# A change to a kernel

A Trainium2 kernel in Tile for eight cores. Each change is traced through the code before it is run; then its result is given, and at the end why.

## The inputs

From the reference program:

~~~python
kernel_name = 'mk_macaron_d1_jaxref_r8_800db0'
~~~

The reference program's inputs, by name, type and shape, before any split over the cores:

~~~text
L0_attn_x: bfloat16 [1, 2048, 128]
L0_attn_Wq: bfloat16 [128, 128]
L0_attn_Wk: bfloat16 [128, 128]
L0_attn_Wv: bfloat16 [128, 128]
L0_attn_Wo: bfloat16 [128, 128]
L0_attn_gn_weight: bfloat16 [128]
L0_attn_gn_bias: bfloat16 [128]
L0_ffn_Wqkv: bfloat16 [6, 128, 3072]
L0_ffn_q_scale: bfloat16 [6, 64]
L0_ffn_k_scale: bfloat16 [6, 64]
L0_ffn_Wo: bfloat16 [6, 1024, 128]
L0_ffn_ln_g: bfloat16 [6, 128]
L0_ffn_ln_b: bfloat16 [6, 128]
L0_ffn_W1: bfloat16 [6, 128, 682]
L0_ffn_b1: bfloat16 [6, 682]
L0_ffn_W2: bfloat16 [6, 341, 128]
L0_ffn_b2: bfloat16 [6, 128]
~~~

## The kernel

This version passes the check below.

~~~python
import math
from contextlib import ExitStack
import ml_dtypes
import numpy as np
import concourse.bass as bass
import concourse.tile as tile
from concourse import mybir
F32 = mybir.dt.float32
BF = mybir.dt.bfloat16
ALU = mybir.AluOpType
ACT = mybir.ActivationFunctionType
AX = mybir.AxisListType
DEP = 6
OWN = 256
TK = 288
TX = 289
LNEXP = "natural_log_exp_and_others"
NEG = -1.0e30
def input_shard_spec():
    return {}
def _consts():
    bf = ml_dtypes.bfloat16
    half = np.arange(0, 64, 2, dtype=np.float64)
    inv = 1.0 / 10000.0 ** (half / 64)
    t = np.arange(TK, dtype=np.float64)
    ph = t[None, :] * inv[:, None]
    base = (half + 0.4 * 64) / (1.4 * 64)
    power = (t - 144) / 16.0
    sc = base[:, None] ** power[None, :]
    tabs = np.stack([np.cos(ph) * sc, np.sin(ph) * sc, np.cos(ph) / sc, np.sin(ph) / sc], 0)
    tabs = np.tile(tabs, (1, 4, 1)).transpose(1, 0, 2)
    c = {"tabs": tabs.astype(bf)}
    p = np.arange(128)
    ident = np.eye(128)
    c["ident"] = ident.astype(bf)
    c["identf"] = ident.astype(np.float32)
    c["cm"] = (ident - 1.0 / 128).astype(np.float32)
    c["cmb"] = c["cm"].astype(bf)
    c["mean"] = np.full((128, 128), 1.0 / 128).astype(bf)
    d2 = np.zeros((128, 32))
    for cc in range(32):
        d2[64 * (cc % 2) : 64 * (cc % 2) + 64, cc] = 1
    c["d2"] = d2.astype(bf)
    e2 = np.zeros((128, 2, 128))
    for h in range(4):
        e2[32 * h, h % 2, 0:64] = 1
        e2[32 * h + 1, h % 2, 64:128] = 1
    c["e2"] = e2.astype(bf)
    oh = np.zeros((128, 2, 32))
    eb = np.zeros((128, 2, 2, 128))
    for k in range(2):
        for pp in range(128):
            oh[pp, k, 4 * k + pp // 32] = 1
            for g in range(4):
                eb[32 * g + 4 * k + pp // 32, k, g % 2, pp] = 1
    c["oh"] = oh.astype(bf)
    c["eb"] = eb.astype(bf)
    r = np.arange(32)[:, None]
    j = (np.arange(128) % 64)[None, :]
    mb = np.where((j >= r) & (j <= r + 32), 0.0, NEG)
    c["mb"] = np.tile(mb, (4, 1)).astype(bf)
    ohq = np.tile(np.eye(32), (4, 8))
    c["ohq"] = ohq.astype(bf)
    onesrow = np.zeros((8, 128, 2, 162))
    onesrow[:, ::32] = 1
    onesrow[0, :, 0, 0:33] = 0
    c["onesrow"] = onesrow.astype(bf)
    m0 = np.stack([np.tile(mb, (4, 1))] * 8)
    m0[0, :, 0:32] = NEG
    c["m0"] = m0.astype(bf)
    fl = np.ones((8, 128, 1))
    fl[0] = 0
    c["flag"] = fl.astype(np.float32)
    gam = 1.0 - np.exp(np.linspace(math.log(1 / 32.0), math.log(1 / 512.0), 8))
    hp = p // 16
    gp = gam[hp]
    s = np.arange(128)
    D = np.zeros((128, 2, 8, 128))
    for h in range(8):
        d0 = s[None, :] - s[:, None]
        D[:, 0, h] = np.where(d0 >= 0, gam[h] ** np.maximum(d0, 0), 0)
        D[:, 1, h] = gam[h] ** (d0 + 128)
    c["dec"] = D.astype(bf)
    c["qdec"] = (gp[:, None] ** (np.arange(256)[None, :] + 1)).astype(bf)
    c["kdec"] = np.stack([gam[None, hp] ** (255 - (s[:, None] + 128 * k)) for k in range(2)], 1).astype(bf)
    hm = np.zeros((128, 8))
    hm[p, hp] = 1
    c["hm"] = hm.astype(np.float32)
    c["b16"] = (hm @ hm.T / (2048.0 * 16.0)).astype(np.float32)
    c["hrow"] = np.broadcast_to(hm.T[None], (128, 8, 128)).astype(bf)
    rw = np.zeros((8, 128, 8))
    for rk in range(8):
        for r2 in range(rk):
            rw[rk, :, r2] = gp ** (256 * (rk - 1 - r2))
    c["rw"] = rw.astype(np.float32)
    return c
class K:
    def __init__(self, tc, ins, outs, es, pid, safe):
        self.tc, self.ins, self.outs, self.pid, self.safe = tc, ins, outs, pid, safe
        self.nc = tc.nc
        ep = es.enter_context
        self.cp = ep(tc.tile_pool(name="cp" + "s" * safe, bufs=1))
        self.wp = ep(tc.tile_pool(name="wp" + "s" * safe, bufs=1))
        self.wk = ep(tc.tile_pool(name="wk" + "s" * safe, bufs=1))
        self.w1 = ep(tc.tile_pool(name="w1" + "s" * safe, bufs=1))
        self.st = ep(tc.tile_pool(name="st" + "s" * safe, bufs=1))
        self.w2 = ep(tc.tile_pool(name="w2" + "s" * safe, bufs=2))
        self.pm = ep(tc.tile_pool(name="pm" + "s" * safe, bufs=2, space=bass.MemoryType.PSUM))
        self.psim = ep(tc.tile_pool(name="psim" + "s" * safe, bufs=1, space=bass.MemoryType.PSUM))
        self.pre = None
        self.gelus = []
    def px(self, s, shape, dt=F32):
        return self.pm.tile(shape, dt, name=f"px{s}", tag=f"px{s}")
    def sb(self, i, shape, dt=F32):
        return self.psim.tile(shape, dt, name=f"S{i}", tag=f"S{i}")
    def load_consts(self):
        nc, cp = self.nc, self.cp
        pid = self.pid
        C = _consts()
        self.c = {}
        ins = self.ins
        x = ins["L0_attn_x"]
        xr = x[0]
        self.xin = cp.tile([128, 3, 128], BF, name="xin")
        ho = ((pid + 7) % 8) * 256 + 223
        nc.sync.dma_start(out=self.xin[0:33, 0, :], in_=xr[bass.ds(ho, 33), :])
        for i in range(2):
            nc.sync.dma_start(out=self.xin[:, 1 + i, :], in_=xr[bass.ds(pid * 256 + 128 * i, 128), :])
        percore = ("m0", "flag", "rw", "onesrow")
        order = ["ident", "cm", "mean", "flag", "tabs", "oh", "eb", "mb", "ohq", "d2", "e2", "m0", "onesrow", "cmb"]
        if self.safe:
            order.append("identf")
        rest = [k for k in C if k not in order]
        def ld(k):
            a = C[k]
            dt = F32 if a.dtype == np.float32 else BF
            d = nc.inline_tensor(a, name=f"c{int(self.safe)}_{k}")
            if k in percore:
                t = cp.tile(list(a.shape[1:]), dt, name="k_" + k)
                nc.sync.dma_start(out=t[:], in_=d[bass.ds(pid, 1)].rearrange("o p ... -> (o p) ..."))
            else:
                t = cp.tile(list(a.shape), dt, name="k_" + k)
                nc.sync.dma_start(out=t[:], in_=d[:])
            self.c[k] = t
        for k in order:
            ld(k)
        rows = cp.tile([44, 128], BF, name="rows")
        q = nc.scalar
        q.dma_start(out=rows[0:6, :], in_=ins["L0_ffn_ln_g"][:, :])
        q.dma_start(out=rows[6:12, :], in_=ins["L0_ffn_ln_b"][:, :])
        q.dma_start(out=rows[12:18, :], in_=ins["L0_ffn_ln_b"][:, :])
        q.dma_start(out=rows[18:19, :], in_=ins["L0_attn_gn_weight"][:].rearrange("(o f) -> o f", o=1))
        q.dma_start(out=rows[19:20, :], in_=ins["L0_attn_gn_bias"][:].rearrange("(o f) -> o f", o=1))
        for r in range(4):
            q.dma_start(out=rows[20:26, 32 * r : 32 * r + 32], in_=ins["L0_ffn_q_scale"][:, 0:32])
            q.dma_start(out=rows[26:32, 32 * r : 32 * r + 32], in_=ins["L0_ffn_q_scale"][:, 32:64])
            q.dma_start(out=rows[32:38, 32 * r : 32 * r + 32], in_=ins["L0_ffn_k_scale"][:, 0:32])
            q.dma_start(out=rows[38:44, 32 * r : 32 * r + 32], in_=ins["L0_ffn_k_scale"][:, 32:64])
        b2r = cp.tile([65, 2, 128], BF, name="b2r")
        b1r = cp.tile([65, 2, 2, 342], BF, name="b1r")
        nc.gpsimd.memset(b1r[:], 0.0)
        for l in range(DEP):
            pp = 32 * (l % 3)
            q.dma_start(
                out=b1r[pp : pp + 1, l // 3, :, 0:341], in_=ins["L0_ffn_b1"][l : l + 1, :].rearrange("o (t c) -> o t c", t=2)
            )
            q.dma_start(out=b2r[pp : pp + 1, l // 3, :], in_=ins["L0_ffn_b2"][l : l + 1, :])
        self.rest = [(ld, k) for k in rest]
        self.rows, self.b1r, self.b2r = rows, b1r, b2r
        self.eps = cp.tile([128, 1], F32, name="eps")
        nc.vector.memset(self.eps[:], 1e-5)
        self.seen = cp.tile([128, 256], F32, name="seen")
        nc.gpsimd.memset(self.seen[:], 0.0)
        self.ones1 = cp.tile([128, 1], F32, name="ones1")
        nc.vector.memset(self.ones1[:], 1.0)
        self.lnb = cp.tile([128, 1], F32, name="lnb")
        nc.vector.memset(self.lnb[:], 10.0 * math.log(2.0))
    def small_params(self):
        nc, cp = self.nc, self.cp
        ps = self.px(0, [128, 64], BF)
        nc.tensor.transpose(ps[:, 0:44], self.rows[:], self.c["ident"][0:44, 0:44])
        self.col = cp.tile([128, 44], F32, name="col")
        nc.vector.tensor_copy(self.col[:], ps[:, 0:44])
        self.lnbb = cp.tile([128, 6], BF, name="lnbb")
        nc.vector.tensor_copy(self.lnbb[:], ps[:, 6:12])
    def load_w(self, l):
        nc, ins = self.nc, self.ins
        W = {}
        W["qk"] = self.wp.tile([128, 2048], BF, name=f"wqk{l}")
        raw = self.st.tile([128, 2048], BF, name="wqkr", tag="wqkr")
        nc.sync.dma_start(out=raw[:], in_=ins["L0_ffn_Wqkv"][l, :, 0:2048])
        src = raw[:].rearrange("p (a h t d) -> p t a h d", a=8, h=4, t=2)
        dst = W["qk"][:].rearrange("p (a t h d) -> p t a h d", a=8, t=2, h=4)
        for t in range(2):
            eng = nc.gpsimd if l else nc.vector
            eng.tensor_copy(dst[:, t], src[:, t])
        W["v"] = self.st.tile([128, 1024], BF, name="wv", tag="wv")
        nc.sync.dma_start(out=W["v"][:], in_=ins["L0_ffn_Wqkv"][l, :, 2048:3072])
        W["o"] = self.st.tile([128, 8, 128], BF, name="wo", tag="wo")
        nc.sync.dma_start(out=W["o"][:], in_=ins["L0_ffn_Wo"][l].rearrange("(c p) f -> p c f", p=128))
        W["w1"] = self.wp.tile([128, 2, 342], BF, name=f"w1{l}")
        nc.gpsimd.memset(W["w1"][:, :, 341:342], 0.0)
        nc.sync.dma_start(out=W["w1"][:, :, 0:341], in_=ins["L0_ffn_W1"][l].rearrange("p (t c) -> p t c", t=2))
        W["w2"] = self.wp.tile([114, 3, 128], BF, name=f"w2{l}")
        nc.gpsimd.memset(W["w2"][:, 2, :], 0.0)
        nc.sync.dma_start(out=W["w2"][:, 0:2, :], in_=ins["L0_ffn_W2"][l, 0:228, :].rearrange("(c p) f -> p c f", p=114))
        nc.sync.dma_start(out=W["w2"][0:113, 2, :], in_=ins["L0_ffn_W2"][l, 228:341, :])
        return W
    def tables(self, l, W):
        nc = self.nc
        tabs = self.c["tabs"]
        t8 = self.wp.tile([128, 2, 2, 2, TK], BF, name=f"t8{l}")
        for k in range(2):
            ca, sb_ = 20 + 12 * k + l, 26 + 12 * k + l
            for i, (tab, col, neg) in enumerate(((0, ca, 1.0), (1, sb_, -1.0), (0, sb_, 1.0), (1, ca, 1.0))):
                nc.gpsimd.tensor_scalar(
                    t8[:, k, i % 2, i // 2, :], tabs[:, 2 * k + tab, :], self.col[:, col : col + 1], neg, ALU.mult, ALU.mult
                )
        W["t8"] = t8
    def prep_a(self, l, W, late=None):
        nc = self.nc
        pt = self.px(1, [128, 1024], BF)
        for p in range(8):
            nc.tensor.transpose(pt[:, 128 * p : 128 * p + 128], W["v"][:, 128 * p : 128 * p + 128], self.c["ident"][:])
        wvt = self.w1.tile([128, 1024], BF, name="wvt", tag="wvt")
        e = [nc.scalar.activation(wvt[:], pt[:], ACT.Copy)]
        b0 = 32 * (l % 3)
        one = self.c["onesrow"][b0 : b0 + 1, 1, 0:1]
        for u in range(2):
            pl = self.px(u, [128, 342])
            o, br = pl[b0 : b0 + 1, :], self.b1r[b0 : b0 + 1, l // 3, u, :]
            nc.tensor.matmul(
                o, lhsT=self.lnbb[:, l : l + 1], rhs=W["w1"][:, u, :], start=True, stop=False, tile_position=(0, b0),
                skip_group_check=True,
            )
            nc.tensor.matmul(o, lhsT=one, rhs=br, start=False, stop=True, tile_position=(b0, b0), skip_group_check=True)
            e.append(nc.scalar.activation(br, o, ACT.Copy))
        if late is not None:
            for i in e:
                self.after(i, late)
        i = (nc.gpsimd if l else nc.vector).tensor_scalar(W["w1"][:], W["w1"][:], self.col[:, l : l + 1], None, ALU.mult)
        if l:
            self.after(i, self.came)
        W["vt"] = wvt
    def prep_b(self, l, W, late=None):
        nc = self.nc
        wvt = W["vt"]
        M = self.wp.tile([128, 16, 128], BF, name=f"M{l}")
        for half in range(2):
            for e in range(2):
                pmm = self.px(e, [128, 512])
                for i in range(4):
                    p = 4 * half + i
                    mm = nc.tensor.matmul(
                        pmm[:, 128 * i : 128 * i + 128],
                        lhsT=wvt[64 * e : 64 * e + 64, 128 * p : 128 * p + 128],
                        rhs=W["o"][64 * e : 64 * e + 64, p, :],
                        start=True, stop=True, tile_position=(64 * e, 0),
                    )
                    if late is not None:
                        self.after(mm, self.w2mm)
                dst = M[:].rearrange("p (a b) f -> p b a f", b=2)[:, e, 4 * half : 4 * half + 4, :]
                src = pmm[:].rearrange("p (a f) -> p a f", f=128)
                if e and late is None:
                    nc.vector.tensor_copy(dst, src)
                else:
                    i = nc.scalar.activation(dst, src, ACT.Copy)
                    if late is not None:
                        self.after(i, late)
        W["M"] = M
    def lnexp(self):
        if self.pre is not None and not self.gelus:
            return
        i = self.nc.scalar.preload_act_table_set(LNEXP)
        for g in self.gelus:
            self.after(i, g)
        self.pre, self.gelus = i, []
    def after(self, i, j):
        self.tc.add_manual_dep(
            i.ins, j.ins.name, mybir.DependencyInfo(mybir.DependencyClass.NoSync, mybir.DependencyReason.DATA), reason="order"
        )
    def sync(self, i, j):
        self.tc.add_manual_dep(
            i.ins, j.ins.name, mybir.DependencyInfo(mybir.DependencyClass.Sync, mybir.DependencyReason.DATA), reason="group"
        )
    def tact(self, *a, **k):
        i = self.nc.scalar.activation(*a, **k)
        if self.pre is not None:
            self.after(i, self.pre)
        return i
    def ln_rstd(self, s, xc, n, rstd):
        nc = self.nc
        sq = self.wk.tile([128, TX], BF, name="lnsq", tag=f"lnsq{s}")
        nc.scalar.activation(sq[:, 0:n], xc[:, 0:n], ACT.Square)
        var = self.px(s, [128, n])
        nc.tensor.matmul(var[:], lhsT=self.c["mean"][:], rhs=sq[:, 0:n], start=True, stop=True)
        self.tact(var[:], var[:], ACT.Ln, bias=self.eps[:])
        return self.tact(rstd[:, 0:n], var[:], ACT.Exp, scale=-0.5)
    def ln_full(self, s, x, dst):
        nc = self.nc
        n = x.shape[1]
        xc = self.px(s, [128, n])
        nc.tensor.matmul(xc[:], lhsT=self.c["cm"][:], rhs=x, start=True, stop=True)
        rstd = self.w1.tile([128, TX], F32, name="rstd", tag=f"rstd{s}")
        self.ln_rstd(s, xc, n, rstd)
        nc.vector.tensor_tensor(dst, xc[:], rstd[:, 0:n], ALU.mult)
    NK = (160, 128)
    K0 = (0, 160)
    XH = (34, 2)
    def attn(self, W):
        nc, c = self.nc, self.c
        X = self.X
        wq = W["qk"][:].rearrange("p (k g t m) -> p k g t m", k=2, g=4, t=2)
        t8 = W["t8"]
        xs = self.w2.tile([128, TK], BF, name="xs", tag="xs")
        KR = self.wk.tile([128, 2, 4, TK], BF, name="KR", tag="KR")
        d = [dict(), dict()]
        banks = {(0, 1): ("S0", "S1", "S2"), (1, 1): ("S3", "px1"), (1, 0): ("S0", "S1"), (0, 0): ("S2", "S3")}
        def shift(s):
            n, k0 = self.NK[s], self.K0[s]
            nc.vector.tensor_copy(xs[0:64, k0 : k0 + n], X[s][0:64, 2 : 2 + n])
            nc.vector.tensor_copy(xs[64:128, k0 : k0 + n], X[s][64:128, 1 : 1 + n])
        def keysT(s):
            px = self.px(s, [128, 2, 128], BF)
            for i in range(4):
                nc.tensor.transpose(
                    px[64 * (i % 2) : 64 * (i % 2) + 64, i // 2, :], xs[:, 128 * s + 32 * i : 128 * s + 32 * i + 64], c["ident"][:],
                    tile_position=(0, 64 * (i % 2)),
                )
            Xw = self.wk.tile([128, 2, 128], BF, name="Xw", tag=f"Xw{s}")
            nc.vector.tensor_copy(Xw[:], px[:])
            d[s]["Xw"] = Xw
        def span(s, k):
            return (self.K0[s], self.NK[s]) if k else (32 + 128 * s, 128)
        def proj(s, k):
            p0, n = span(s, k)
            qb = self.wk.tile([128, 8, n], BF, name="qb", tag=f"qb{s}{k}")
            sq = self.wk.tile([128, 8, n], BF, name="sq", tag=f"sq{s}{k}")
            if k:
                d[s]["ss"] = self.px(s, [128, self.NK[s]])
            per = 512 // n
            for b, tag in enumerate(banks[s, k]):
                cs = list(range(per * b, min(8, per * b + per)))
                ps = (self.pm if tag[0] == "p" else self.psim).tile([128, len(cs), n], F32, name=tag, tag=tag)
                for j, cc in enumerate(cs):
                    nc.tensor.matmul(ps[:, j, :], lhsT=wq[:, k, cc % 4, cc // 4], rhs=xs[:, p0 : p0 + n], start=True, stop=True)
                nc.scalar.activation(qb[:, cs[0] : cs[-1] + 1, :], ps[:], ACT.Copy)
            d[s]["qb", k], d[s]["sq", k] = qb, sq
        def squares(s, k):
            p0, n = span(s, k)
            qb, sq, ss = d[s]["qb", k], d[s]["sq", k], d[s]["ss"]
            for t in range(2):
                sl = slice(4 * t, 4 * t + 4)
                if k:
                    nc.scalar.activation(sq[:, sl, :], qb[:, sl, :], ACT.Square)
                else:
                    (nc.vector if s else nc.gpsimd).tensor_tensor(sq[:, sl, :], qb[:, sl, :], qb[:, sl, :], ALU.mult)
                for g in range(4):
                    o = self.NK[s] - n
                    mm = nc.tensor.matmul(
                        ss[32 * g : 32 * g + 32, o : o + n], lhsT=c["oh"][:, k, :], rhs=sq[:, 4 * t + g, :],
                        start=(k == 1 and t == 0), stop=(k == 0 and t == 1), tile_position=(0, 32 * g), skip_group_check=True,
                    )
                    if s == 0 and k == 0:
                        self.after(mm, d[1]["pb", 0])
        def rot(s, k):
            p0, n = span(s, k)
            qb = d[s]["qb", k][:].rearrange("p (t g) n -> p t g n", t=2)
            if k:
                ma = KR[:, :, :, p0 : p0 + n]
            else:
                QR = self.wk.tile([128, 2, 4, 128], BF, name="QR", tag=f"QR{s}")
                d[s]["QR"] = QR
                ma = QR[:]
            mb = self.w1.tile([128, 2, 4, n], BF, name="mb", tag=f"mb{s}{k}")
            shp = [128, 2, 4, n]
            nc.vector.tensor_tensor(ma, qb, t8[:, k, 0, :, p0 : p0 + n].unsqueeze(2).to_broadcast(shp), ALU.mult)
            nc.vector.tensor_tensor(mb[:], qb[:, ::-1], t8[:, k, 1, :, p0 : p0 + n].unsqueeze(2).to_broadcast(shp), ALU.mult)
            e0 = nc.vector if s == 0 and k == 0 else nc.gpsimd
            e1 = nc.gpsimd if s == 0 and k == 1 else nc.vector
            for t, eng in ((0, e0), (1, e1)):
                eng.tensor_tensor(ma[:, t], ma[:, t], mb[:, t], ALU.add)
            d[s]["ma", k] = ma
        def rnorm(s, ks):
            n = self.NK[s]
            sc = self.w2.tile([128, n], F32, name="ssc", tag=f"ssc{s}")
            nc.vector.tensor_scalar(sc[:], d[s]["ss"][:], 1e-24, None, ALU.max)
            self.tact(sc[:], sc[:], ACT.Ln, scale=float(2.0**20))
            rT = self.w2.tile([128, n], BF, name="rT", tag=f"rT{s}")
            self.tact(rT[:], sc[:], ACT.Exp, scale=-0.5, bias=self.lnb[:])
            for k in ks:
                d[s]["rT", k] = rT
        def norm(s, k):
            p0, n = span(s, k)
            o = self.NK[s] - n
            rT, ma = d[s]["rT", k], d[s]["ma", k]
            bcs = self.wk.tile([128, 4, n], BF, name="bcs", tag=f"bcs{s}{k}")
            pb = [self.px(s, [128, 2, n]) for _ in range(2)]
            for j in range(2):
                for b in range(2):
                    r = slice(64 * b, 64 * b + 64)
                    d[s]["pb", k] = nc.tensor.matmul(
                        pb[b][:, j, :], lhsT=c["eb"][r, k, j, :], rhs=rT[r, o : o + n], start=True, stop=True,
                        tile_position=(64 * b, 0),
                    )
            for b in range(2):
                nc.scalar.activation(bcs[:, 2 * b : 2 * b + 2, :], pb[b][:], ACT.Copy)
            nc.vector.tensor_tensor(ma, ma, bcs[:].unsqueeze(1).to_broadcast([128, 2, 4, n]), ALU.mult)
        def sim(s):
            S = [self.sb(h, [128, 256]) for h in range(4)]
            for wi in range(2):
                for h in range(4):
                    r = slice(32 * h, 32 * h + 32)
                    i = nc.tensor.matmul(
                        S[h][:, 128 * wi : 128 * wi + 128], lhsT=c["m0" if s == 0 and wi == 0 else "mb"][r, :], rhs=c["ohq"][r, 0:128],
                        start=(wi == 0), stop=False, tile_position=(32 * h, 0), skip_group_check=True,
                    )
                    if "exp" in d[1 - s]:
                        self.sync(i, d[1 - s]["exp"])
            d[s]["S"] = S
        def sim2(s, wi, behind=None):
            QR, S = d[s]["QR"], d[s]["S"]
            for wi in (wi,):
                for g in range(4):
                    for t in range(2):
                        for par in range(2):
                            i = 2 * wi + par
                            for h in range(4):
                                r = slice(32 * h, 32 * h + 32)
                                o = 128 * wi + 32 * g
                                kk = 128 * s + 32 * i
                                mm = nc.tensor.matmul(
                                    S[h][64 * par : 64 * par + 64, o : o + 32],
                                    lhsT=KR[r, t, g, kk : kk + 64], rhs=QR[r, t, g, 32 * i : 32 * i + 32],
                                    start=False, stop=(t == 1), tile_position=(32 * h, 64 * par), skip_group_check=True,
                                )
                                if behind is not None:
                                    self.after(mm, behind)
                                    behind = None
            return mm
        def soft(s):
            S = d[s]["S"]
            P = self.wk.tile([128, 4, 256], BF, name="P", tag=f"P{s}")
            den = self.px(s, [128, 256])
            for h in range(4):
                e = self.tact(P[:, h, :], self.less_max(s, S[h]) if self.safe else S[h][:], ACT.Exp, scale=8.0)
            d[s]["exp"] = e
            for h in range(4):
                i = nc.tensor.matmul(
                    den[32 * h : 32 * h + 32, :], lhsT=c["d2"][:], rhs=P[:, h, :], start=True, stop=True, tile_position=(0, 32 * h)
                )
                self.sync(i, e)
            d[s]["den"] = i
            ld = self.wk.tile([128, 256], F32, name="ld", tag=f"ld{s}")
            self.tact(ld[:], den[:], ACT.Ln)
            rd = self.wk.tile([128, 256], BF, name="rd", tag=f"rd{s}")
            d[s]["rdi"] = self.tact(rd[:], ld[:], ACT.Exp, scale=-1.0)
            nc.gpsimd.tensor_tensor(ld[:], ld[:], ld[:], ALU.mult)
            nc.gpsimd.tensor_tensor(self.seen[:], self.seen[:], ld[:], ALU.add)
            d[s].update(P=P, rd=rd)
        def spread(s, behind=None):
            rd = d[s]["rd"]
            pd = [self.px(s, [128, 2, 256]) for _ in range(2)]
            for i in range(2):
                for h2 in range(2):
                    r = slice(64 * h2, 64 * h2 + 64)
                    mm = nc.tensor.matmul(
                        pd[h2][:, i, :], lhsT=c["e2"][r, i, :], rhs=rd[r, :], start=True, stop=True, tile_position=(64 * h2, 0)
                    )
                    if behind is not None:
                        self.after(mm, behind)
                        behind = None
            d[s].update(pd=pd, spread=mm)
            return mm
        def pnorm(s):
            P, pd = d[s]["P"], d[s]["pd"]
            for h2 in range(2):
                nc.vector.tensor_tensor(P[:, 2 * h2 : 2 * h2 + 2, :], P[:, 2 * h2 : 2 * h2 + 2, :], pd[h2][:], ALU.mult)
        def pv(s):
            P, Xw = d[s]["P"], d[s]["Xw"]
            U = self.wk.tile([128, 4, 4, 4, 32], BF, name="U", tag=f"U{s}")
            for wi in range(2):
                for par in range(2):
                    r = slice(64 * par, 64 * par + 64)
                    pu = self.sb(2 * wi + par, [128, 4, 128])
                    mm = nc.tensor.matmul(
                        pu[:], lhsT=Xw[r, wi, :], rhs=P[r, :, 128 * wi : 128 * wi + 128], start=True, stop=True,
                        tile_position=(64 * par, 0),
                    )
                    if s:
                        self.after(mm, d[0]["den"])
                    dst = U[:, 2 * wi + par].rearrange("p h g q -> p h (g q)")
                    if par:
                        nc.vector.tensor_copy(dst, pu[:])
                    else:
                        self.uevac = nc.scalar.activation(dst, pu[:], ACT.Copy)
                        if s and wi:
                            self.after(self.uevac, d[0]["rdi"])
            d[s]["U"] = U
        def mout(s):
            U = d[s]["U"]
            po = self.px(s, [128, 4, 32])
            for g in range(4):
                for h in range(4):
                    mm = nc.tensor.matmul(
                        po[:], lhsT=W["M"][:, 4 * g + h, :], rhs=U[:, :, h, g, :],
                        start=(h == 0 and g == 0), stop=(h == 3 and g == 3),
                    )
                    if s:
                        self.after(mm, d[0]["spread"])
            own = X[s][:, self.XH[s] : self.XH[s] + 128]
            nc.vector.tensor_tensor(own, po[:].rearrange("p a b -> p (a b)"), own, ALU.add)
        shift(0)
        proj(0, 1)
        shift(1)
        proj(1, 1)
        squares(0, 1)
        rot(0, 1)
        proj(1, 0)
        rnorm(0, (1,))
        squares(1, 1)
        rot(1, 1)
        squares(1, 0)
        rnorm(1, (0, 1))
        norm(0, 1)
        proj(0, 0)
        rot(1, 0)
        norm(1, 1)
        norm(1, 0)
        keysT(1)
        squares(0, 0)
        sim(1)
        sim2(1, 0)
        sim2(1, 1)
        rnorm(0, (0,))
        rot(0, 0)
        norm(0, 0)
        keysT(0)
        soft(1)
        sim(0)
        sim2(0, 1, spread(1, sim2(0, 0)))
        pnorm(1)
        soft(0)
        pv(1)
        spread(0)
        pnorm(0)
        pv(0)
        mout(1)
        self.recv()
        mout(0)
        nc.vector.tensor_copy(X[1][:, 0:2], X[0][:, 160:162])
    def recv(self):
        nc = self.nc
        hg = self.w2.tile([128, 8, 34], F32, name="hg", tag="hg")
        self.gather(hg, self.X[1][:, 96:130])
        src = hg[:, bass.ds((self.pid + 7) % 8, 1), :].rearrange("p o f -> p (o f)")
        self.came = nc.gpsimd.tensor_scalar(self.X[0][:, 0:34], src, self.c["flag"][:], None, ALU.mult)
    def ffn(self, W, l):
        nc, c, X = self.nc, self.c, self.X
        d = [None] * 4
        last = []
        def head(s):
            n = self.XH[s] + 127
            xs = self.w2.tile([128, n], BF, name="xs2", tag=f"xs2{s}")
            i0 = nc.vector.tensor_copy(xs[0:64, :], X[s][0:64, 1 : 1 + n])
            i1 = nc.vector.tensor_copy(xs[64:128, :], X[s][64:128, 0:n])
            if last:
                self.after(i0, last[0])
            last[:] = [i1]
            xc = self.px(s, [128, n])
            nc.tensor.matmul(xc[:], lhsT=c["cmb"][:], rhs=xs[:], start=True, stop=True)
            rstd = self.w1.tile([128, TX], F32, name="rstd", tag=f"rstd{s}")
            d[s + 2] = self.ln_rstd(s, xc, n, rstd)
            xn = self.wk.tile([128, n], BF, name="xn", tag=f"xn{s}")
            nc.vector.tensor_tensor(xn[:], xc[:], rstd[:, 0:n], ALU.mult)
            d[s] = xn
        def tail(s):
            n = self.XH[s] + 127
            xn = d[s]
            b0 = 32 * (l % 3)
            hh = self.wk.tile([114, 3, n], BF, name="hh", tag=f"hh{s}")
            pp = [None, None]
            for u in (1, 0):
                pp[u] = self.sb(2 * s + u, [114, 3, n])
                for i in range(3):
                    nc.tensor.matmul(
                        pp[u][:, i, :], lhsT=self.b1r[b0 : b0 + 1, l // 3, u, 114 * i : 114 * i + 114],
                        rhs=c["onesrow"][b0 : b0 + 1, s, 0:n], start=(i == 0), stop=False, tile_position=(b0, 0), skip_group_check=True,
                    )
            for u in (1, 0):
                for i in range(3):
                    nc.tensor.matmul(
                        pp[u][:, i, :], lhsT=W["w1"][:, u, 114 * i : 114 * i + 114], rhs=xn[:], start=False, stop=(i == 2),
                        skip_group_check=True,
                    )
            po = self.px(s, [128, n])
            nc.tensor.matmul(
                po[:], lhsT=self.b2r[b0 : b0 + 1, l // 3, :], rhs=c["onesrow"][b0 : b0 + 1, s, 0:n], start=True, stop=False,
                tile_position=(b0, 0), skip_group_check=True,
            )
            ge = self.wk.tile([114, 3, n], BF, name="ge", tag=f"ge{s}")
            gi = nc.scalar.activation(ge[:], pp[1][:], ACT.Gelu)
            for i in d[2:]:
                self.after(gi, i)
            self.gelus.append(gi)
            nc.vector.tensor_tensor(hh[:], pp[0][:], ge[:], ALU.mult)
            for i in range(3):
                self.w2mm = nc.tensor.matmul(po[:], lhsT=W["w2"][:, i, :], rhs=hh[:, i, :], start=False, stop=(i == 2), skip_group_check=True)
            xx = X[s][:, 1 : 1 + n]
            nc.vector.tensor_tensor(xx, po[:], xx, ALU.add)
        head(0)
        head(1)
        tail(0)
        tail(1)
    def retention(self, z, x1):
        nc, c, cp = self.nc, self.c, self.cp
        wt = self.wt
        qT = cp.tile([128, 256], BF, name="r_qT")
        kT = cp.tile([128, 256], BF, name="r_kT")
        pq = self.px(0, [128, 512])
        nc.tensor.matmul(pq[:, 0:256], lhsT=wt[:, 0, :], rhs=z[:], start=True, stop=True)
        nc.tensor.matmul(pq[:, 256:512], lhsT=wt[:, 1, :], rhs=z[:], start=True, stop=True)
        nc.scalar.activation(qT[:], pq[:, 0:256], ACT.Copy)
        nc.vector.tensor_copy(kT[:], pq[:, 256:512])
        kn = cp.tile([128, 2, 128], BF, name="r_kn")
        vn = cp.tile([128, 2, 128], BF, name="r_vn")
        for s in range(2):
            pk = self.px(1, [128, 256])
            nc.tensor.matmul(pk[:], lhsT=z[:, 128 * s : 128 * s + 128], rhs=wt[:, 1:3, :], start=True, stop=True)
            nc.vector.tensor_tensor(kn[:, s, :], pk[:, 0:128], c["kdec"][:, s, :], ALU.mult)
            nc.scalar.activation(vn[:, s, :], pk[:, 128:256], ACT.Copy)
        pS = self.px(0, [128, 128])
        for s in range(2):
            nc.tensor.matmul(pS[:], lhsT=kn[:, s, :], rhs=vn[:, s, :], start=(s == 0), stop=(s == 1))
        hmb = c["hm"][:].unsqueeze(2).to_broadcast([128, 8, 16])
        Sm = cp.tile([128, 8, 16], F32, name="r_Sm")
        nc.vector.tensor_tensor(Sm[:], pS[:].rearrange("p (h e) -> p h e", e=16), hmb, ALU.mult)
        Sl = cp.tile([128, 16], F32, name="r_Sl")
        nc.vector.tensor_reduce(Sl[:], Sm[:].rearrange("p h e -> p e h"), AX.X, ALU.add)
        Sg = cp.tile([128, 8, 16], F32, name="r_Sg")
        self.gather(Sg, Sl[:])
        vm = self.wk.tile([128, 2, 8, 128], BF, name="r_vm", tag="U0")
        for s in range(2):
            nc.vector.tensor_tensor(vm[:, s], c["hrow"][:], vn[:, s, :].unsqueeze(1).to_broadcast([128, 8, 128]), ALU.mult)
        qm = self.wk.tile([128, 8, 256], BF, name="r_qm", tag="U1")
        for h in range(8):
            nc.vector.tensor_scalar(qm[:, h, :], qT[:], c["hm"][:, h : h + 1], None, ALU.mult)
        py = self.psim.tile([128, 256], F32, name="py", tag="S0")
        A = [self.wk.tile([128, 8, 128], BF, name=f"r_A{i}", tag=("qb00", "qb10", "qb11")[i]) for i in range(3)]
        combos = [(0, 0, 0), (0, 1, 1), (1, 1, 0)]
        for i, (s, t, d) in enumerate(combos):
            for hh in range(2):
                pa = self.px(hh, [128, 512])
                nc.tensor.matmul(
                    pa[:], lhsT=kT[:, 128 * s : 128 * s + 128], rhs=qm[:, 4 * hh : 4 * hh + 4, 128 * t : 128 * t + 128],
                    start=True, stop=True,
                )
                nc.vector.tensor_tensor(
                    A[i][:, 4 * hh : 4 * hh + 4, :], pa[:].rearrange("p (h t) -> p h t", t=128),
                    c["dec"][:, d, 4 * hh : 4 * hh + 4, :], ALU.mult,
                )
        Sw = cp.tile([128, 8, 16], F32, name="r_Sw")
        nc.vector.tensor_tensor(Sw[:], Sg[:], c["rw"][:].unsqueeze(2).to_broadcast([128, 8, 16]), ALU.mult)
        Si = cp.tile([128, 16], F32, name="r_Si")
        nc.vector.tensor_reduce(Si[:], Sw[:].rearrange("p r e -> p e r"), AX.X, ALU.add)
        Sb = cp.tile([128, 8, 16], BF, name="r_Sb")
        nc.vector.tensor_tensor(Sb[:], hmb, Si[:].unsqueeze(1).to_broadcast([128, 8, 16]), ALU.mult)
        qd = cp.tile([128, 256], BF, name="r_qd")
        nc.vector.tensor_tensor(qd[:], qT[:], c["qdec"][:], ALU.mult)
        nc.tensor.matmul(py[:], lhsT=Sb[:].rearrange("p h e -> p (h e)"), rhs=qd[:], start=True, stop=False, skip_group_check=True)
        for i, (s, t, d) in enumerate(combos):
            for h in range(8):
                nc.tensor.matmul(
                    py[:, 128 * t : 128 * t + 128], lhsT=vm[:, s, h, :], rhs=A[i][:, h, :], start=False,
                    stop=(i == 2 and h == 7), skip_group_check=True,
                )
        y = cp.tile([128, 256], F32, name="r_y")
        ys = cp.tile([128, 256], F32, name="r_ys")
        st = cp.tile([128, 2], F32, name="r_st")
        nc.scalar.activation(y[:], py[:], ACT.Copy, accum_out=st[:, 0:1])
        nc.scalar.activation(ys[:], py[:], ACT.Square, accum_out=st[:, 1:2])
        sg = cp.tile([128, 8, 2], F32, name="r_sg")
        self.gather(sg, st[:])
        s2 = cp.tile([128, 2], F32, name="r_s2")
        nc.vector.tensor_reduce(s2[:], sg[:].rearrange("p r e -> p e r"), AX.X, ALU.add)
        pz = self.px(0, [128, 2])
        nc.tensor.matmul(pz[:], lhsT=c["b16"][:], rhs=s2[:], start=True, stop=True)
        mv = cp.tile([128, 8], F32, name="r_mv")
        nc.vector.tensor_copy(mv[:, 0:2], pz[:])
        nc.vector.tensor_tensor(mv[:, 2:3], mv[:, 0:1], mv[:, 0:1], ALU.mult)
        nc.vector.tensor_tensor(mv[:, 3:4], mv[:, 1:2], mv[:, 2:3], ALU.subtract)
        self.tact(mv[:, 4:5], mv[:, 3:4], ACT.Ln, bias=self.eps[:])
        self.tact(mv[:, 5:6], mv[:, 4:5], ACT.Exp, scale=-0.5)
        nc.vector.tensor_tensor(mv[:, 6:7], mv[:, 5:6], self.col[:, 18:19], ALU.mult)
        nc.vector.tensor_tensor(mv[:, 7:8], mv[:, 0:1], mv[:, 6:7], ALU.mult)
        nb = cp.tile([128, 1], F32, name="r_nb")
        nc.vector.tensor_tensor(nb[:], self.col[:, 19:20], mv[:, 7:8], ALU.subtract)
        yn = cp.tile([128, 256], BF, name="r_yn")
        nc.vector.tensor_scalar(yn[:], y[:], mv[:, 6:7], nb[:], ALU.mult, ALU.add)
        pr = self.px(1, [128, 256])
        nc.tensor.matmul(pr[:], lhsT=wt[:, 3, :], rhs=yn[:], start=True, stop=True)
        nc.vector.tensor_tensor(x1[:, 33:TX], pr[:], x1[:, 33:TX], ALU.add)
    def gather(self, dst, src):
        with self.tc.collective(replica_groups=[list(range(8))], shared_outs=[dst[:]], sems=1) as cc:
            (recv,) = cc.sems
            cc.remote_dma_broadcast_einops(dst[:], src, remote_sem=recv, repeat="R p f -> S p R f")
            cc.wait_inc(recv, 16, acquire=[dst[:]])
    def stack(self, Ws, first):
        for l in range(DEP):
            if first and l + 1 < DEP:
                Ws.append(self.load_w(l + 1))
            self.lnexp()
            if first and l == 0:
                self.tables(0, Ws[0])
            self.attn(Ws[l])
            if first and l + 1 < DEP:
                self.tables(l + 1, Ws[l + 1])
            if first and l == 1:
                self.late_loads()
            if first and l + 1 < DEP:
                self.prep_a(l + 1, Ws[l + 1], self.uevac)
            self.ffn(Ws[l], l)
            if first and l + 1 < DEP:
                self.lnexp()
                self.prep_b(l + 1, Ws[l + 1], self.pre)
    def split(self, x):
        nc = self.nc
        nc.vector.tensor_copy(self.X[0][:, 1:162], x[:, 0:161])
        nc.vector.tensor_copy(self.X[1][:, 1:130], x[:, 160:TX])
    def halo(self, x):
        nc = self.nc
        hg = self.w2.tile([128, 8, 33], F32, name="hg33", tag="hg")
        snd = self.w2.tile([128, 33], F32, name="snd33", tag="snd")
        nc.vector.tensor_copy(snd[:], x[:, TX - 33 : TX])
        self.gather(hg, snd[:])
        src = hg[:, bass.ds((self.pid + 7) % 8, 1), :].rearrange("p o f -> p (o f)")
        nc.vector.tensor_scalar(x[:, 0:33], src, self.c["flag"][:], None, ALU.mult)
    def less_max(self, s, S):
        nc = self.nc
        idf = self.c["identf"]
        a = self.wk.tile([128, 256], F32, name="sfa", tag="sfa")
        nc.vector.tensor_copy(a[:], S[:])
        for wi in range(2):
            cs = slice(128 * wi, 128 * wi + 128)
            pt = self.px(s, [128, 128])
            nc.tensor.transpose(pt[:], a[:, cs], idf[:])
            m = self.wk.tile([128, 2], F32, name="sfm", tag="sfm")
            nc.vector.tensor_reduce(m[:], pt[:].rearrange("c (w k) -> c w k", w=2), AX.X, ALU.max)
            mw = self.wk.tile([128, 2, 64], F32, name="sfw", tag="sfw")
            nc.vector.tensor_copy(mw[:], m[:].unsqueeze(2).to_broadcast([128, 2, 64]))
            pm = self.px(s, [128, 128])
            nc.tensor.transpose(pm[:], mw[:].rearrange("c w k -> c (w k)"), idf[:])
            nc.vector.tensor_tensor(a[:, cs], a[:, cs], pm[:], ALU.subtract)
        return a[:]
    def late_loads(self):
        nc, cp = self.nc, self.cp
        for f, k in self.rest:
            f(k)
        wr = cp.tile([128, 4, 128], BF, name="wr")
        for i, k in enumerate("qkvo"):
            nc.sync.dma_start(out=wr[:, i, :], in_=self.ins["L0_attn_W" + k][:, :])
        pw = self.px(0, [128, 4, 128], BF)
        for i in range(4):
            nc.tensor.transpose(pw[:, i, :], wr[:, i, :], self.c["ident"][:])
        self.wt = cp.tile([128, 4, 128], BF, name="wt")
        nc.vector.tensor_copy(self.wt[:], pw[:])
    def merge(self, x0):
        nc = self.nc
        for i in range(2):
            o = x0[:, 33 + 128 * i : 161 + 128 * i]
            nc.vector.scalar_tensor_tensor(o, self.X[i][:, self.XH[i] : self.XH[i] + 128], 0.5, o, ALU.mult, ALU.add)
    def run(self, flag):
        nc, cp = self.nc, self.cp
        self.load_consts()
        c = self.c
        Ws = [self.load_w(0)]
        self.small_params()
        x0 = cp.tile([128, TX], F32, name="x0")
        x = cp.tile([128, TX], F32, name="x")
        self.X = [cp.tile([128, 34 + 128], F32, name="xA"), cp.tile([128, 2 + 128], F32, name="xB")]
        for t in self.X:
            nc.gpsimd.memset(t[:], 0.0)
        px = self.px(0, [128, 512], BF)
        nc.tensor.transpose(px[:, 0:33], self.xin[0:33, 0, :], c["ident"][0:33, 0:33])
        for i in range(2):
            nc.tensor.transpose(px[:, 64 + 128 * i : 192 + 128 * i], self.xin[:, 1 + i, :], c["ident"][:])
        nc.vector.tensor_copy(x0[:, 0:33], px[:, 0:33])
        nc.vector.tensor_copy(x0[:, 33:TX], px[:, 64:320])
        self.lnexp()
        self.ln_full(0, x0[:], x[:])
        nc.vector.tensor_scalar(x[:, 0:33], x[:, 0:33], c["flag"][:], None, ALU.mult)
        self.split(x)
        self.prep_a(0, Ws[0])
        self.prep_b(0, Ws[0])
        self.stack(Ws, True)
        self.merge(x0)
        self.lnexp()
        z = cp.tile([128, 256], BF, name="z")
        self.ln_full(1, x0[:, 33:TX], z[:])
        self.retention(z, x0)
        self.halo(x0)
        self.ln_full(0, x0[:], x[:])
        self.split(x)
        self.stack(Ws, False)
        self.merge(x0)
        pf = self.px(0, [128, 2, 128])
        for i in range(2):
            nc.tensor.transpose(pf[:, i, :], x0[:, 33 + 128 * i : 161 + 128 * i], c["identf"][:])
        yo = cp.tile([128, 257], BF, name="yo")
        top = cp.tile([128, 1], F32, name="top")
        nc.vector.tensor_scalar(self.seen[:], self.seen[:], 1600.0, None, ALU.is_le)
        nc.vector.tensor_reduce(top[:], self.seen[:], AX.X, ALU.min)
        nc.vector.tensor_scalar(yo[:, 256:257], top[:], -1.0, 1.0, ALU.mult, ALU.add)
        nc.vector.tensor_copy(yo[:, 0:256], pf[:].rearrange("p a b -> p (a b)"))
        yg = cp.tile([128, 8, 257], BF, name="yg")
        self.gather(yg, yo[:])
        out = self.outs[0][0].rearrange("(r i p) f -> i p r f", r=8, i=2)
        for i, q in enumerate((nc.sync, nc.scalar)):
            q.dma_start(out=out[i], in_=yg[:, :, 128 * i : 128 * i + 128])
        if self.safe:
            return
        bad = cp.tile([128, 1], F32, name="bad")
        nc.vector.tensor_reduce(bad[:], yg[:, :, 256:257].rearrange("p r o -> p (r o)"), AX.X, ALU.add)
        pb = self.px(0, [1, 1])
        nc.tensor.matmul(pb[:], lhsT=bad[:], rhs=self.ones1[:], start=True, stop=True)
        nc.vector.tensor_scalar(flag[:], pb[:], 0.0, None, ALU.is_gt)
def kernel(tc, ins, outs):
    nc = tc.nc
    pid = nc.partition_id()
    with ExitStack() as keep:
        pool = keep.enter_context(tc.tile_pool(name="keep", bufs=1))
        flag = pool.tile([1, 1], mybir.dt.int32, name="flag")
        with ExitStack() as es:
            K(tc, ins, outs, es, pid, False).run(flag)
        again = nc.values_load(flag[0:1, 0:1], min_val=0, max_val=1)
        with tc.If(again > 0):
            with ExitStack() as es:
                K(tc, ins, outs, es, pid, True).run(None)
~~~

## The check

Each version is built for the chip and then run in the instruction-level simulator with its race detector on. The run must end, and the outputs must be finite and agree with the reference within bounds. A version can fail by a data race, a semaphore race, a deadlock, NaN or inf, wrong values, a read of memory that it has not written, or a refusal by the build. The simulator fills memory that was never written with NaN and refuses most reads of bytes that still belong to an earlier tile. Tile gives a tile its slot at its first write; tiles of one tag take their slots in the order in which the code first writes them, while other ready work may be reordered; a deadlock over slots is found when the kernel is built.

## Change 1, to the kernel above

~~~diff
--- before.py
+++ after.py
@@ -107,7 +107,7 @@
         self.w2 = ep(tc.tile_pool(name="w2" + "s" * safe, bufs=2))
         self.pm = ep(tc.tile_pool(name="pm" + "s" * safe, bufs=2, space=bass.MemoryType.PSUM))
         self.psim = ep(tc.tile_pool(name="psim" + "s" * safe, bufs=1, space=bass.MemoryType.PSUM))
-        self.pre = None
+        self.pre = self.add1 = None
         self.gelus = []
     def px(self, s, shape, dt=F32):
         return self.pm.tile(shape, dt, name=f"px{s}", tag=f"px{s}")
@@ -319,7 +319,9 @@
         def shift(s):
             n, k0 = self.NK[s], self.K0[s]
             nc.vector.tensor_copy(xs[0:64, k0 : k0 + n], X[s][0:64, 2 : 2 + n])
-            nc.vector.tensor_copy(xs[64:128, k0 : k0 + n], X[s][64:128, 1 : 1 + n])
+            i = nc.vector.tensor_copy(xs[64:128, k0 : k0 + n], X[s][64:128, 1 : 1 + n])
+            if s == 0 and self.add1 is not None:
+                self.after(self.add1, i)
         def keysT(s):
             px = self.px(s, [128, 2, 128], BF)
             for i in range(4):
@@ -328,7 +330,7 @@
                     tile_position=(0, 64 * (i % 2)),
                 )
             Xw = self.wk.tile([128, 2, 128], BF, name="Xw", tag=f"Xw{s}")
-            nc.vector.tensor_copy(Xw[:], px[:])
+            d[s]["Xwi"] = nc.vector.tensor_copy(Xw[:], px[:])
             d[s]["Xw"] = Xw
         def span(s, k):
             return (self.K0[s], self.NK[s]) if k else (32 + 128 * s, 128)
@@ -344,7 +346,10 @@
                 ps = (self.pm if tag[0] == "p" else self.psim).tile([128, len(cs), n], F32, name=tag, tag=tag)
                 for j, cc in enumerate(cs):
                     nc.tensor.matmul(ps[:, j, :], lhsT=wq[:, k, cc % 4, cc // 4], rhs=xs[:, p0 : p0 + n], start=True, stop=True)
-                nc.scalar.activation(qb[:, cs[0] : cs[-1] + 1, :], ps[:], ACT.Copy)
+                if (s, k, b) == (0, 1, 1):
+                    nc.vector.tensor_copy(qb[:, cs[0] : cs[-1] + 1, :], ps[:])
+                else:
+                    nc.scalar.activation(qb[:, cs[0] : cs[-1] + 1, :], ps[:], ACT.Copy)
             d[s]["qb", k], d[s]["sq", k] = qb, sq
         def squares(s, k):
             p0, n = span(s, k)
@@ -354,7 +359,7 @@
                 if k:
                     nc.scalar.activation(sq[:, sl, :], qb[:, sl, :], ACT.Square)
                 else:
-                    (nc.vector if s else nc.gpsimd).tensor_tensor(sq[:, sl, :], qb[:, sl, :], qb[:, sl, :], ALU.mult)
+                    (nc.vector if s or t else nc.gpsimd).tensor_tensor(sq[:, sl, :], qb[:, sl, :], qb[:, sl, :], ALU.mult)
                 for g in range(4):
                     o = self.NK[s] - n
                     mm = nc.tensor.matmul(
@@ -384,7 +389,10 @@
         def rnorm(s, ks):
             n = self.NK[s]
             sc = self.w2.tile([128, n], F32, name="ssc", tag=f"ssc{s}")
-            nc.vector.tensor_scalar(sc[:], d[s]["ss"][:], 1e-24, None, ALU.max)
+            i = nc.vector.tensor_scalar(sc[:], d[s]["ss"][:], 1e-24, None, ALU.max)
+            if (s, ks) == (0, (0,)):
+                self.after(d[1]["nq"], i)
+                self.after(d[1]["Xwi"], i)
             self.tact(sc[:], sc[:], ACT.Ln, scale=float(2.0**20))
             rT = self.w2.tile([128, n], BF, name="rT", tag=f"rT{s}")
             self.tact(rT[:], sc[:], ACT.Exp, scale=-0.5, bias=self.lnb[:])
@@ -405,7 +413,7 @@
                     )
             for b in range(2):
                 nc.scalar.activation(bcs[:, 2 * b : 2 * b + 2, :], pb[b][:], ACT.Copy)
-            nc.vector.tensor_tensor(ma, ma, bcs[:].unsqueeze(1).to_broadcast([128, 2, 4, n]), ALU.mult)
+            d[s]["nq"] = nc.vector.tensor_tensor(ma, ma, bcs[:].unsqueeze(1).to_broadcast([128, 2, 4, n]), ALU.mult)
         def sim(s):
             S = [self.sb(h, [128, 256]) for h in range(4)]
             for wi in range(2):
@@ -483,7 +491,7 @@
                 for par in range(2):
                     r = slice(64 * par, 64 * par + 64)
                     pu = self.sb(2 * wi + par, [128, 4, 128])
-                    mm = nc.tensor.matmul(
+                    d[s]["pv"] = mm = nc.tensor.matmul(
                         pu[:], lhsT=Xw[r, wi, :], rhs=P[r, :, 128 * wi : 128 * wi + 128], start=True, stop=True,
                         tile_position=(64 * par, 0),
                     )
@@ -494,7 +502,7 @@
                         nc.vector.tensor_copy(dst, pu[:])
                     else:
                         self.uevac = nc.scalar.activation(dst, pu[:], ACT.Copy)
-                        if s and wi:
+                        if s:
                             self.after(self.uevac, d[0]["rdi"])
             d[s]["U"] = U
         def mout(s):
@@ -507,7 +515,7 @@
                         start=(h == 0 and g == 0), stop=(h == 3 and g == 3),
                     )
                     if s:
-                        self.after(mm, d[0]["spread"])
+                        self.after(mm, d[0]["spread"] if g < 2 else d[0]["pv"])
             own = X[s][:, self.XH[s] : self.XH[s] + 128]
             nc.vector.tensor_tensor(own, po[:].rearrange("p a b -> p (a b)"), own, ALU.add)
         shift(0)
@@ -538,7 +546,8 @@
         keysT(0)
         soft(1)
         sim(0)
-        sim2(0, 1, spread(1, sim2(0, 0)))
+        sim2(0, 0)
+        spread(1, sim2(0, 1))
         pnorm(1)
         soft(0)
         pv(1)
@@ -607,7 +616,7 @@
             for i in range(3):
                 self.w2mm = nc.tensor.matmul(po[:], lhsT=W["w2"][:, i, :], rhs=hh[:, i, :], start=False, stop=(i == 2), skip_group_check=True)
             xx = X[s][:, 1 : 1 + n]
-            nc.vector.tensor_tensor(xx, po[:], xx, ALU.add)
+            self.add1 = nc.vector.tensor_tensor(xx, po[:], xx, ALU.add)
         head(0)
         head(1)
         tail(0)
~~~

### Trace

1. The diff, hunk by hunk.
 - `__init__`: `self.add1` starts as None, once per `K` object.
 - `shift`: the second `xs` copy is kept as `i`. For s == 0, `self.after(self.add1, i)` is called if `add1` exists. It touches `X[0]` and tag `xs`.
 - `keysT`: the `Xw` copy is kept as `d[s]["Xwi"]`.
 - `proj`: for (0, 1, 1), bank S1, the evacuation moves from ScalarE to VectorE.
 - `squares`: for s == 0, k == 0, t == 1 the square moves from GpSimd to VectorE.
 - `rnorm`: for (0, (0,)), `nq` and `Xwi` of half 1 are put after the `ss` clamp.
 - `norm`: the final multiply is kept as `nq`.
 - `pv`: the matmul is kept as `d[s]["pv"]`; both ScalarE evacuations of half 1 follow `rdi` of half 0.
 - `mout`: for half 1, g = 0,1 follow `spread` of half 0, and g = 2,3 follow its last `pv`.
 - Call order: `spread(1)` follows all of `sim2(0, 1)` instead of `sim2(0, 0)`, and `sim2(0, 1)` loses its `behind`.
 - `tail`: the X add is kept as `self.add1`.

2. Direction of the edges. `after(self, i, j)` calls `add_manual_dep(i.ins, j.ins.name, ...)`. Existing uses such as `self.after(gi, i)` over `d[2:]` and `self.after(i, g)` in `lnexp` make the first argument follow the second. So `self.after(self.add1, i)` makes the stored FFN add, written earlier in the code, follow a later copy. The edge is NoSync, and both instructions are on VectorE. It constrains the order in which they are scheduled.

3. `proj` on VectorE. `nc.vector.tensor_copy(qb[:, cs[0] : cs[-1] + 1, :], ps[:])` with n = 160 has per = 3, so b = 1 covers cs = 3,4,5. The source is fp32 PSUM [128,3,160], 1920 bytes, within one 2 KiB bank. The destination is bf16 in SBUF. The Trainium skill's PSUM page lets VectorE read PSUM in any dtype. The copy has one tensor input, and the three matmuls write `ps` before it. This closes.

4. `squares(0, 0)`, t = 1, on VectorE: `sq[:, 4:8]` from `qb[:, 4:8]`, both inputs the same SBUF view starting at partition 0, so one quadrant. Its writer is `proj(0, 0)`, whose evacuations stay on ScalarE. GpSimd and VectorE write disjoint t slices of `sq00`. This closes.

5. `rnorm(0, (0,))`. At that call `d[1]["nq"]` is the multiply of `norm(1, 0)`, the later of the two `norm(1, ...)` calls. Question: does the clamp need either `nq` or `Xwi`? The clamp reads `ss` of half 0, ended by the `squares(0, 0)` matmuls. Those follow `d[1]["pb", 0]`, which is a matmul of `norm(1, 0)` feeding `bcs`, upstream of `nq`. Their `sq00` comes from `qb00`, whose banks S2 and S3 were last read by the `proj` evacuations. No input comes from `QR1` or `Xw1`.

6. Slots around those edges. `keysT(1)` holds a px1 slot until `Xwi`. The squares and clamp of half 0 use the `ss` tile, already live in px0, so they need no px1 slot. The `sim(1)` tiles S0..S3 come after `proj(0, 0)` and hold until `soft(1)`. `norm(0, 0)` and `keysT(0)` take px0. No chain leads back to `nq` or `Xwi`; these two forward edges form no cycle.

7. `pv`, `mout` and `spread`. `d[0]["rdi"]` is set in `soft(0)` before `pv(1)` is traced, and depends on `den` of half 0 but not on `pv(1)`. The `pv(1)` matmuls already follow that `den`. For `mout(1)`, `d[0]["pv"]` exists since `pv(0)` precedes it in code; `pv(0)` needs S slots freed by the half-1 evacuations, not `mout(1)`. `spread(1, sim2(0, 1))` follows matmuls that do not read `pd` of half 1. These close.

8. `add1` inside one stack, first trip. At l = 0 of the first stack `add1` is None, so no edge. `ffn(l=0)` runs tail(0) and tail(1); the last assignment is the s = 1 add, writing `X[1][:, 1:130]`. At l = 1, `shift(0)` reads `X[0][64:128, 1:161]` into `xs`. The writer there is tail(0)'s add on `X[0]`, a different tile from `X[1]`. Tag `xs` has bufs=2, so at l = 2 the slot needed belongs to l = 0, finished before. The add can therefore follow the copy, and `shift(1)` follows the add as a read of `X[1]`. The middle trips and l = 5 of this stack are the same.

9. `add1` across the two stacks. After l = 5 of the first stack, `self.add1` is the s = 1 add of that layer. No printed line resets it: it is assigned only in `__init__` and `tail`. `run` continues on the same object with `self.merge(x0)`, `ln_full(1, ...)`, `retention`, `halo`, `ln_full(0, ...)`, `split(x)` and `self.stack(Ws, False)`. So at l = 0 of the second stack, `s == 0 and self.add1 is not None` holds, and the old add is put after the new copy.

10. Question: can that old add wait for the new copy? The data chain is:
 - the add writes `X[1][:, 1:130]`;
 - `merge` with i = 1 reads `self.X[1][:, 2:130]` and updates `x0[:, 161:289]`;
 - `ln_full(1, x0[:, 33:TX], z[:])` reads it, and `retention` adds into `x1[:, 33:TX]`, which is `x0`;
 - `halo(x0)` sends `x[:, TX - 33 : TX]` and fills columns 0..32;
 - `ln_full(0, x0[:], x[:])` reads all of `x0` and writes `x`;
 - `split` writes `self.X[0][:, 1:162]` from `x[:, 0:161]`;
 - `shift(0)` reads `X[0][64:128, 1:161]`.
 Every link is a read after a write of the same bytes. The new copy needs the old add, and the manual edge makes the old add need the new copy. This is a cycle with no free member.

11. Could NoSync weaken it? Both ends sit on VectorE's one in-order queue. The copy would have to be placed before the add, while the copy's input derives from the add through other engines and gathers. No order satisfies both. The guard does not help, since it tests only None. The safe `K` object builds the same cycle inside the `If`.

12. Weighing. The moved engines and the remaining edges close in steps 3 to 8. The fault is in step 9's stale `add1`: it is certain on every schedule and independent of data. It should be met when the schedule is built, before any value is computed. The one remaining doubt is builder handling of an edge to an older instruction, which no printed line settles. The forecast is a deadlock found at the build.

Verdict before the run: it deadlocks (chance of passing: 5 in 100).

### Result

The version deadlocked.

~~~text
concourse.bass_interp.DeadlockException: Deadlock detected!
Core 0, ins I-4711, InstTensorTensor from kernel.py::619 deadlocked waiting for instruction I-4874, InstTensorCopy from kernel.py::322 to start in instruction I-4711
Core 0, ins I-4713, InstTensorScalarPtr from kernel.py::780 deadlocked waiting for instruction I-4711, InstTensorTensor from kernel.py::619 to complete in instruction I-4713
Core 0, ins I-4717, InstMatmult from kernel.py::303 deadlocked waiting for instruction I-4713, InstTensorScalarPtr from kernel.py::780 to complete in instruction I-4717
Core 0, ins I-4720, InstActivation from kernel.py::294 deadlocked waiting for instruction I-4717, InstMatmult from kernel.py::303 to complete in instruction I-4720
Core 0, ins I-4722, InstMatmult from kernel.py::296 deadlocked waiting for instruction I-4720, InstActivation from kernel.py::294 to complete in instruction I-4722
Core 0, ins I-4722, InstMatmult from kernel.py::296 deadlocked waiting for instruction I-4717, InstMatmult from kernel.py::303 to start in instruction I-4722
Core 0, ins I-4723, InstActivation from kernel.py::287 deadlocked waiting for instruction I-4722, InstMatmult from kernel.py::296 to complete in instruction I-4723
Core 0, ins I-4723, InstActivation from kernel.py::287 deadlocked waiting for instruction I-4717, InstMatmult from kernel.py::303 to start in instruction I-4723
Core 0, ins I-4724, InstActivation from kernel.py::287 deadlocked waiting for instruction I-4723, InstActivation from kernel.py::287 to complete in instruction I-4724
Core 0, ins I-4724, InstActivation from kernel.py::287 deadlock
~~~

## Trying a fix

Steps 9 and 10 found this fault. I-4711 is the stale `add1` add (line 619) waiting for I-4874, the `shift` copy (line 322); I-4713 is `merge`, waiting for I-4711. The print is cut before the chain closes. `stack` must forget `add1` on entry, which serves both objects.

~~~diff
--- before.py
+++ after.py
@@ -716,4 +716,5 @@
             cc.wait_inc(recv, 16, acquire=[dst[:]])
     def stack(self, Ws, first):
+        self.add1 = None
         for l in range(DEP):
             if first and l + 1 < DEP:
~~~

The reset leaves the edge only between neighbouring layers of one stack, where the copy reads `X[0]` and the delayed add writes `X[1]`, so no data path closes a cycle. The printed waits begin at the last add of the first stack, which suggests that the earlier edges resolved. The patch adds no tile, count or space. The remaining risk is a fault in the second stack or the safe arm that the first one hid. Chance of passing: 88 in 100.

The patched version passed the check.

The run confirms that with `self.add1 = None` at the start of `stack` the build orders everything and the check passes; the patched version was not run on a chip. The patch cures the fault for the check and keeps every hunk and the edges between layers. It gives up only the edge that crosses the stacks. A reset in `run` before `self.stack(Ws, False)` would serve too. No hunk was tested alone.

## Why change 1 failed

The deciding rule, from code and message: an instruction cannot be ordered after one whose input derives from it. Within one stack the edge is satisfiable, because the stored add is the s = 1 add on `X[1]` and the next layer's `shift(0)` reads `X[0]`. Before the change no manual edge pointed from an FFN add to a later copy, so between the two stacks nothing made the old add wait for the new copy.

On a chip. The build stops while the instructions are being ordered, so no program exists and nothing reaches a chip.

The trace in hindsight. The decisive steps are 9 and 10, and both hold. The recounted numbers hold too: 1920 bytes for [128,3,160] in fp32, `X[1][:, 1:130]` for n = 129, `x0[:, 161:289]` for i = 1.

The result settles step 2's direction, inferred from existing calls, and step 12's doubt about how the builder treats such an edge. The pass of the patched version supports steps 3 to 8 in the check. The same cycle in the safe object (step 11) follows from the code but is not named in the printed message.

To carry over. When an instruction handle is stored on an object so that an older instruction is ordered after a later one, check every later use up to the object's end, here the second call of `stack`: if the later instruction already has to wait for the stored one, through data as here or through a slot or another edge, the new edge closes a cycle, and a None test does not notice a stale handle.
